# A change to a kernel

A Trainium2 kernel in raw Bass. Each change is traced through the code before it is run; then its result is given, and at the end why.

## The inputs

From the reference program:

~~~python
kernel_name = 'mk_adaln_d1_jaxref_r8_c516b9'
~~~

The reference program's inputs, by name, type and shape:

~~~text
L0_attn_x: float32 [2, 512, 256]
L0_attn_in_proj_w: float32 [1288, 256]
L0_attn_conv_w: float32 [768, 1, 4]
L0_attn_conv_b: float32 [768]
L0_attn_A_log: float32 [8]
L0_attn_D: float32 [8]
L0_attn_dt_bias: float32 [8]
L0_attn_norm_w: float32 [512]
L0_attn_out_proj_w: float32 [256, 512]
L0_ffn_Wg: float32 [256, 8]
L0_ffn_W1: float32 [8, 256, 352]
L0_ffn_W3: float32 [8, 256, 352]
L0_ffn_W2: float32 [8, 352, 256]
L0_ffn_sw1: float32 [256, 352]
L0_ffn_sw3: float32 [256, 352]
L0_ffn_sw2: float32 [352, 256]
L0_c: float32 [2, 256]
L0_wmod: float32 [256, 1536]
~~~

## The kernel

This version passes the check below. Parts that the changes do not touch are left out, as marked.

~~~python
from contextlib import ExitStack
import concourse.bass as bass
from concourse import mybir
P = 128
D = 256
KD = D // P
NB = 2
L = 512
NT = NB * L // P
TB = L // P
DI = 512
MD = DI // P
NH = 8
HD = DI // NH
NS = 128
Q = 64
NQ = P // Q
TAPS = 4
MC = MD + 2
DPROJ = 2 * DI + 2 * NS + NH
NE = 8
EB = 4
CAP = NB * L // NE
HID = 352
JH = 3
HJ = [0, P, HID - P]
DUP = HJ[1] + P - HJ[2]
EPS = 1e-5
C_CW = 0
C_CB = C_CW + MC * TAPS
C_NW = C_CB + MC
C_D = C_NW + MD
C_AL = C_D + MD
C_DB = C_AL + NH
C_C = C_DB + NH
C_WG = C_C + KD * NB
NPACK = C_WG + KD * NE
SA, CA, GA, SB, CB, GB = range(6)
def build(nc, x, in_w, out_w, pack, wmod, w1, w3, w2, sw1, sw3, sw2, out):
    f32, bf16, i32 = mybir.dt.float32, mybir.dt.bfloat16, mybir.dt.int32
    ALU, ACT, AX = mybir.AluOpType, mybir.ActivationFunctionType, mybir.AxisListType
    mod_rows = nc.dram_tensor("mod_rows", (NB, 4, D), f32, kind="Internal").ap()
    xd = nc.dram_tensor("xd", (NE * CAP + NB * L, D), f32, kind="Internal").ap()
    oe = nc.dram_tensor("oe", (NE * CAP, D), f32, kind="Internal").ap()
    with ExitStack() as ctx:
        def sb(name, shape, dt=f32):
            return ctx.enter_context(nc.sbuf_tensor(name, shape, dt))
        def sem(name):
            return ctx.enter_context(nc.semaphore(name))
        ident = sb("ident", [P, P])
        ones = sb("ones", [P, P])
# ... lines 52 to 64 left out
        xs = sb("xs", [P, NT, D])
# ... lines 66 to 76 left out
        mrow = sb("mrow", [P, NB, 4, D])
        wog = sb("wog", [P, NB, MD, D])
# ... lines 79 to 84 left out
        mv2 = sb("mv2", [P, NT, 2])
        ve2 = sb("ve2", [P, NT])
        rstd2 = sb("rstd2", [P, NT])
        xn = sb("xn", [P, NT, D])
        h2 = xn
        cent = sb("cent", [P, D])
# ... lines 91 to 94 left out
        NDT = NT * NH
# ... lines 96 to 117 left out
        ydx = sb("ydx", [P, 2, MD, P])
        yg = sb("yg", [P, 2, MD, P])
        sq = sb("sq", [P, 2, MD, P])
        mrow_sb = ydx[0:NB, :, :, :].rearrange("b r m n -> b (r m n)").rearrange("b (q d) -> b q d", d=D)
        gside, gtest = (m[0:NB, :, :, :].rearrange("b r m n -> b (r m n)")
                        .rearrange("b (u s d) -> b u s d", u=2, s=2) for m in (yg, sq))
        rv = sb("rv", [P, NT])
        rr = sb("rr", [P, NT])
        h2T = hT
# ... lines 127 to 152 left out
        bank = [ctx.enter_context(nc.psum_tensor(f"bank{i}", [P, 512], f32))[:, :] for i in range(8)]
        SEG, XY, BG, YD, YOFF, MISC = 0, 2, 3, 4, 5, 7
        ST = [1, 6]
# ... lines 156 to 158 left out
        out_ps = bank[MISC][:, 0:D]
        small_ps = bank[ST[0]][:, 0:(2 + NQ) * TB * NH]
        ssq_ps = bank[MISC][:, 352:352 + NT]
        lg_ps = bank[MISC][:, 360:360 + NT * NE]
        pos_ps = bank[MISC][:, 424:424 + NT * NE]
        b_ps = bank[BG][:, 0:P]
        g_ps = bank[BG][:, P:P + Q]
        h2T_ps = bank[BG][:, 2 * P:4 * P]
# ... lines 167 to 180 left out
        s_al, s_xdd, s_sdec, s_yg = sem("a_masked"), sem("x_decayed"), sem("state_decayed"), sem("y_gated")
        s_rr, s_rstd2, s_shg, s_pad = sem("rrms"), sem("rstd2"), sem("shared_gated"), sem("w2_pads")
        s_sc, s_hT, s_tap, s_xc, s_zs = sem("silu_c"), sem("hT"), sem("first_tap"), sem("conv_silu"), sem("z_silu")
        s_mraw, s_dec, s_l, s_btok = sem("mod_rows_raw"), sem("decays"), sem("decay_matrix"), sem("b_tokens")
        s_sq, s_h2T = sem("y_squared"), sem("h2T")
        s_sg, s_xdT, s_ex = sem("up_silu"), sem("slots_T"), sem("gate_exp")
        s_vc = sem("vector_chain")
        s_ve, s_xn, s_mcol, s_conv = sem("variance"), sem("x_normed"), sem("mod_cols"), sem("conv_done")
        s_nabs, s_dt, s_wog = sem("neg_abs"), sem("time_steps"), sem("wo_gated")
        s_m, s_xdt, s_gm = sem("m_matrix"), sem("x_dt"), sem("g_masked")
        s_yoffe, s_y, s_st = sem("yoff_scaled"), sem("y_sum"), sem("states")
        s_ydx, s_rv, s_x1, s_ve2, s_h2 = sem("y_plus_dx"), sem("mean_square"), sem("x1"), sem("variance2"), sem("h2_rows")
        s_sh, s_oh, s_dest, s_gate = sem("logits_shifted"), sem("one_hot"), sem("slots"), sem("gates")
        s_act, s_oes, s_fin = sem("up_act"), sem("expert_rows"), sem("final_rows")
        p_mc, p_mt, p_hT, p_dt, p_proj = sem("p_mod_cols"), sem("p_mod_rows"), sem("p_hT"), sem("p_dt"), sem("p_proj")
        p_small, p_xtok, p_bg, p_seg = sem("p_small"), sem("p_x_tokens"), sem("p_b_g"), sem("p_seg")
        p_yd, p_yoff, p_st, p_yT, p_out = sem("p_y_diag"), sem("p_y_off"), sem("p_state"), sem("p_yT"), sem("p_out")
        p_h2T, p_lg, p_pos = sem("p_h2T"), sem("p_logits"), sem("p_positions")
        p_up, p_xdT, p_dn, p_sd = sem("p_up"), sem("p_slots_T"), sem("p_down"), sem("p_shared_down")
        block = ctx.enter_context(nc.Block())
        def tok(c):
            return slice(c * P, (c + 1) * P)
        def seq(b):
            return slice(b * L, (b + 1) * L)
        def decays_before(c, q):
            return NQ * c + q + 1 - (c // TB + 1)
        PROJ = [0, 1, MC, 2, 3, MC + 1, 4, 5, MC + 2, MC + 3]
        NPROJ = MC + MD
        def place(b, q):
            return b * NPROJ + PROJ.index(q)
        UPS = [("shared", b, j) for b in range(NB) for j in range(JH)] + [("expert", e, 0) for e in range(NE)]
        NSH = NB * JH
# ... lines 213 to 238 left out
            def load_expert(e):
                q = e % EB
                if e >= EB:
                    sp.wait_ge(p_dn, e - EB + 1)
                sp.dma_start(ew1[:, q, :, :], w1[e].rearrange("(k p) n -> p k n", p=P)).then_inc(s_ew[e], 16)
                sp.dma_start(ew3[:, q, :, :], w3[e].rearrange("(k p) n -> p k n", p=P)).then_inc(s_ew[e], 16)
                sp.dma_start(ew2[:, q, 0:2, :], w2[e, 0:2 * P, :].rearrange("(j p) n -> p j n", p=P)).then_inc(s_ew[e], 16)
                sp.dma_start(ew2[DUP:P, q, 2, :], w2[e, 2 * P:HID, :]).then_inc(s_ew[e], 16)
# ... lines 247 to 264 left out
        def _(pool):
            chained = [0]
            def then_wait(ins):
                chained[0] += 1
                ins.then_inc(s_pc, 1)
                pool.wait_ge(s_pc, chained[0])
# ... lines 271 to 325 left out
            def masked_a(c):
                if c >= 2:
                    pool.wait_ge(p_seg, c - 1)
                pool.tensor_tensor(al[:, c % 2, :, :], le[:, :].unsqueeze(1).to_broadcast([P, NH, Q]),
                                   a[:, c, :].unsqueeze(2).to_broadcast([P, NH, Q]), ALU.mult).then_inc(s_al, 1)
            def rest_decay(c):
                pool.wait_ge(s_xdt, c + 1)
                pool.wait_ge(s_dec, c // TB + 1)
                if c >= 2:
                    pool.wait_ge(p_st, NQ * (c - 1))
                pool.tensor_tensor(xdd[:, c % 2, :].rearrange("p (h d) -> p h d", h=NH),
                                   xdt[:, c % 2, :].rearrange("p (h d) -> p h d", h=NH),
                                   dec[:, c // TB, 1, c % TB, :].unsqueeze(2).to_broadcast([P, NH, HD]),
                                   ALU.mult).then_inc(s_xdd, 1)
            def decayed_state(c, q):
                if c % TB == 0 and q == 0:
                    return
                pool.wait_ge(s_st, NQ * c + q)
                before = st[:, c % 2, 0, :] if q else st[:, (c - 1) % 2, NQ - 1, :]
                pool.tensor_tensor(stdec[:, q, :].rearrange("p (h d) -> p h d", h=NH),
                                   before.rearrange("p (h d) -> p h d", h=NH),
                                   dec[:, c // TB, 2 + q, c % TB, :].unsqueeze(2).to_broadcast([P, NH, HD]),
                                   ALU.mult).then_inc(s_sdec, 1)
            def gated(c):
                pool.wait_ge(s_ydx, c + 1)
                pool.wait_ge(s_zs, MD * (c // TB + 1))
                if c >= 2:
                    pool.wait_ge(p_out, c - 1)
                pool.tensor_tensor(yg[:, c % 2, :, :], ydx[:, c % 2, :, :], zs[:, :, tok(c)], ALU.mult).then_inc(s_yg, 1)
# ... lines 355 to 359 left out
            def gated_shared_weights(b):
                pool.wait_ge(s_rowin, 16)
                pool.wait_ge(s_sh2, 32)
                pool.wait_ge(s_pad, 1)
                pool.tensor_tensor(shw2g[:, b, :, :], shw2[:, :, :],
                                   mrow[:, b, GB - GA, :].unsqueeze(1).to_broadcast([P, JH, D]),
                                   ALU.mult).then_inc(s_shg, 1)
            def rrms(c):
                pool.wait_ge(s_rv, c + 1)
                pool.tensor_tensor(rr[:, c:c + 1], rv[:, c:c + 1], neg_half[:, 0:1], ALU.pow).then_inc(s_rr, 1)
            def norm2(c):
                pool.wait_ge(s_ve2, c + 1)
                pool.tensor_tensor(rstd2[:, c:c + 1], ve2[:, c:c + 1], neg_half[:, 0:1], ALU.pow).then_inc(s_rstd2, 1)
            def scatter(b):
                pool.wait_ge(s_dest, b + 1)
                pool.wait_ge(s_zeroed, 16 * NE)
                for t in range(b * TB, (b + 1) * TB):
                    pool.indirect_dma_start(out=xd, out_offset=bass.IndirectOffsetOnAxis(ap=dest[:, t:t + 1], axis=0),
                                            in_=h2[:, t, :], in_offset=None).then_inc(s_scat, 16)
            for c in range(NT + 3):
                if c + 1 < NT:
                    rest_decay(c + 1)
                    decayed_state(c + 1, 0)
                if c + 2 < NT:
                    masked_a(c + 2)
                if 0 <= c - 2 < NT:
                    rrms(c - 2)
                if c + 1 < NT:
                    decayed_state(c + 1, 1)
                if 0 <= c - 1 < NT:
                    gated(c - 1)
                if 0 <= c - 2 < NT:
                    norm2(c - 2)
                if 2 <= c < 2 + NB:
                    gated_shared_weights(c - 2)
                if c == NT + 1:
                    scatter(0)
            scatter(1)
            pool.wait_ge(s_oeout, 16 * NE)
            for t in range(NT):
# ... lines 400 to 402 left out
        def _(act):
# ... lines 404 to 406 left out
            def hT_out(b):
                for k in range(KD):
                    act.wait_ge(p_hT, KD * b + k + 1)
                    act.activation(hT[:, k, seq(b)], bank[k], ACT.Identity,
                                   bias=mcol[:, (SA * NB + b) * KD + k:(SA * NB + b) * KD + k + 1],
                                   scale=mcol[:, (CA * NB + b) * KD + k:(CA * NB + b) * KD + k + 1]).then_inc(s_hT, 1)
            def first_tap(b, m):
                n, i = place(b, m), b * MC + m
                act.wait_ge(p_proj, n + 1)
                if i >= 3:
                    act.wait_ge(s_xc, i - 2)
                act.activation(acc[:, i % 3, :], bank[proj_bank[n % 4]], ACT.Identity,
                               bias=pk[:, C_CB + m:C_CB + m + 1],
                               scale=pk[:, C_CW + m * TAPS + TAPS - 1:C_CW + m * TAPS + TAPS]).then_inc(s_tap, 1)
            def conv_silu(i):
                b, m = divmod(i, MC)
                act.wait_ge(s_conv, i + 1)
                act.activation(xcT[:, m, seq(b)], acc[:, i % 3, :], ACT.Silu).then_inc(s_xc, 1)
            def z_silu(b, m):
                n = place(b, MC + m)
                act.wait_ge(p_proj, n + 1)
                act.activation(zs[:, m, seq(b)], bank[proj_bank[n % 4]], ACT.Silu).then_inc(s_zs, 1)
# ... lines 429 to 447 left out
            def decays(b):
                act.wait_ge(p_small, b + 1)
                act.activation(dec[:, b, :, :, :].rearrange("p q t h -> p (q t h)"), small_ps, ACT.Exp).then_inc(s_dec, 1)
            def decay_matrix(c):
                act.wait_ge(p_seg, c + 1)
                if c >= 2:
                    act.wait_ge(p_yd, c - 1)
                act.activation(lm[:, c % 2, :, :].rearrange("p h l -> p (h l)"),
                               bank[SEG], ACT.Exp).then_inc(s_l, 1)
            def b_tokens(c):
                act.wait_ge(p_bg, c + 1)
                if c >= 2:
                    act.wait_ge(p_st, NQ * (c - 1))
                act.activation(btok[:, c % 2, :], b_ps, ACT.Copy).then_inc(s_btok, 1)
            decays(0)
            b_tokens(0)
            decay_matrix(0)
            for c in range(NT + 4):
                if c + 1 < NT:
                    if (c + 1) % TB == 0:
                        decays((c + 1) // TB)
                    b_tokens(c + 1)
                    decay_matrix(c + 1)
                if 0 <= c - 1 < NT:
                    act.wait_ge(s_yg, c)
                    if c - 1 >= 2:
                        act.wait_ge(p_out, c - 2)
                    act.activation(sq[:, (c - 1) % 2, :, :].rearrange("p m n -> p (m n)"),
                                   yg[:, (c - 1) % 2, :, :].rearrange("p m n -> p (m n)"), ACT.Square).then_inc(s_sq, 1)
                if 0 <= c - 3 < NT:
                    t = c - 3
                    act.wait_ge(p_h2T, t + 1)
                    act.activation(h2T[:, :, tok(t)], h2T_ps.rearrange("p (k n) -> p k n", k=KD), ACT.Copy).then_inc(s_h2T, 1)
            def up_silu(u):
                kind, e, j = UPS[u]
                act.wait_ge(p_up, u + 1)
                if u >= 2:
                    act.wait_ge(s_act, u - 1)
                n = L if kind == "shared" else JH * P
                act.activation(sg[:, u % 2, 0:n], bank[up_bank[u % 2][0]][:, 0:n], ACT.Silu).then_inc(s_sg, 1)
            def slots_T(e):
                act.wait_ge(p_xdT, e + 1)
                if e >= 2:
                    act.wait_ge(p_up, NSH + e - 1)
                act.activation(xdT[:, e % 2, :, :].rearrange("p k n -> p (k n)"),
                               bank[xdT_bank[e % 2]][:, 0:KD * P], ACT.Copy).then_inc(s_xdT, 1)
            for u in range(NSH):
                up_silu(u)
            slots_T(0)
            for e in range(NE):
                if e + 1 < NE:
                    slots_T(e + 1)
                up_silu(NSH + e)
            act.wait_ge(s_sh, NB)
            act.activation(ex[:, :, :].rearrange("p t e -> p (t e)"), sh[:, :, :].rearrange("p t e -> p (t e)"),
                           ACT.Exp).then_inc(s_ex, 1)
        @block.vector
        def _(dve):
            vec = nc.vector
            chained = [0]
            def then_wait(ins):
                chained[0] += 1
                ins.then_inc(s_vc, 1)
                dve.wait_ge(s_vc, chained[0])
# ... lines 512 to 525 left out
            def conv(b, m):
                n, i = place(b, m), b * MC + m
                dve.wait_ge(s_tap, i + 1)
                ps = bank[proj_bank[n % 4]]
                for s in range(1, TAPS):
                    w = C_CW + m * TAPS + TAPS - 1 - s
                    ins = vec.scalar_tensor_tensor(acc[:, i % 3, s:L], ps[:, 0:L - s], pk[:, w:w + 1],
                                                   acc[:, i % 3, s:L], ALU.mult, ALU.add)
                    if s < TAPS - 1:
                        then_wait(ins)
                ins.then_inc(s_conv, 1)
# ... lines 537 to 571 left out
            def gated_out_weights(b):
                dve.wait_ge(s_rowin, 16)
                dve.wait_ge(s_wo, 16)
                for m in range(MD):
                    vec.scalar_tensor_tensor(wog[:, b, m, :], wo[:, m, :], pk[:, C_NW + m:C_NW + m + 1],
                                             mrow[:, b, 0, :], ALU.mult, ALU.mult).then_inc(s_wog, 1)
            def x_dt(c):
                dve.wait_ge(p_xtok, c + 1)
                if c >= 2:
                    dve.wait_ge(p_yd, c - 1)
                    dve.wait_ge(s_xdd, c - 1)
                vec.tensor_tensor(xdt[:, c % 2, :].rearrange("p (h d) -> p h d", h=NH),
                                  bank[XY].rearrange("p (h d) -> p h d", h=NH),
                                  dt[:, c, :].unsqueeze(2).to_broadcast([P, NH, HD]), ALU.mult).then_inc(s_xdt, 1)
            def g_masked(c):
                dve.wait_ge(s_btok, c + 1)
                vec.tensor_tensor(gm[:, c % 2, :], g_ps, le[:, :], ALU.mult).then_inc(s_gm, 1)
            def m_matrix(c):
                dve.wait_ge(s_l, c + 1)
                dve.wait_ge(s_gm, c + 1)
                vec.tensor_tensor(lm[:, c % 2, :, :], lm[:, c % 2, :, :],
                                  gm[:, c % 2, :].unsqueeze(1).to_broadcast([P, NH, Q]), ALU.mult).then_inc(s_m, 1)
            def y_sum(c):
                dve.wait_ge(p_yoff, c + 1)
                dve.wait_ge(s_dec, c // TB + 1)
                vec.tensor_tensor(yoff.rearrange("p (h d) -> p h d", h=NH),
                                  bank[YOFF].rearrange("p (h d) -> p h d", h=NH),
                                  dec[:, c // TB, 0, c % TB, :].unsqueeze(2).to_broadcast([P, NH, HD]),
                                  ALU.mult).then_inc(s_yoffe, 1)
                dve.wait_ge(s_yoffe, c + 1)
                dve.wait_ge(p_yd, c + 1)
                if c >= 2:
                    dve.wait_ge(p_yT, c - 1)
                vec.tensor_tensor(y[:, c % 2, :], yoff, bank[YD], ALU.add).then_inc(s_y, 1)
            def state(c, q):
                dve.wait_ge(p_st, NQ * c + q + 1)
                if c >= 2:
                    dve.wait_ge(p_yoff, c - 1)
                if c % TB == 0 and q == 0:
                    vec.tensor_copy(st[:, c % 2, q, :], bank[ST[q]]).then_inc(s_st, 1)
                    return
                dve.wait_ge(s_sdec, decays_before(c, q))
                vec.tensor_tensor(st[:, c % 2, q, :], stdec[:, q, :], bank[ST[q]], ALU.add).then_inc(s_st, 1)
            def y_plus_dx(c):
                dve.wait_ge(p_yT, c + 1)
                if c >= 2:
                    dve.wait_ge(s_yg, c - 1)
                for m in range(MD):
                    ins = vec.scalar_tensor_tensor(ydx[:, c % 2, m, :], xcT[:, m, tok(c)], pk[:, C_D + m:C_D + m + 1],
                                                   bank[XY][:, m * P:(m + 1) * P], ALU.mult, ALU.add)
                ins.then_inc(s_ydx, 1)
            def mean_square(t):
                dve.wait_ge(p_out, t + 1)
                vec.tensor_scalar(rv[:, t:t + 1], ssq_ps[:, t:t + 1], 1.0 / DI, EPS, ALU.mult, ALU.add).then_inc(s_rv, 1)
            def norm2(t):
                b = t // TB
                dve.wait_ge(s_rr, t + 1)
                vec.scalar_tensor_tensor(xs[:, t, :], out_ps, rr[:, t:t + 1], xs[:, t, :],
                                         ALU.mult, ALU.add).then_inc(s_x1, 1)
                dve.wait_ge(s_x1, t + 1)
                then_wait(vec.bn_stats(stats2[:, :], xs[:, t, :]))
                then_wait(vec.bn_aggr(mv2[:, t, :], stats2[:, :]))
                vec.tensor_scalar(ve2[:, t:t + 1], mv2[:, t, 1:2], EPS, None, ALU.add).then_inc(s_ve2, 1)
                then_wait(vec.scalar_tensor_tensor(cent[:, :], xs[:, t, :], mv2[:, t, 0:1], mrow[:, b, CB - GA, :],
                                                   ALU.subtract, ALU.mult))
                dve.wait_ge(s_rstd2, t + 1)
                vec.scalar_tensor_tensor(h2[:, t, :], cent[:, :], rstd2[:, t:t + 1], mrow[:, b, SB - GA, :],
                                         ALU.mult, ALU.add).then_inc(s_h2, 1)
            def route(b):
                ts, n = slice(b * TB, (b + 1) * TB), [P, TB, NE]
                lg = lg_ps.rearrange("p (t e) -> p t e", e=NE)[:, ts, :]
                dve.wait_ge(p_lg, (b + 1) * TB)
                then_wait(vec.tensor_reduce(mx[:, ts], lg, AX.X, ALU.max))
                ins = vec.tensor_tensor(sh[:, ts, :], lg, mx[:, ts].unsqueeze(2).to_broadcast(n), ALU.subtract)
                ins.then_inc(s_sh, 1)
                dve.wait_ge(s_sh, b + 1)
                then_wait(vec.scalar_tensor_tensor(cand[:, ts, :], sh[:, ts, :], 0.0, rank[:, :, :], ALU.is_ge, ALU.mult))
                then_wait(vec.tensor_reduce(best[:, ts], cand[:, ts, :], AX.X, ALU.max))
                then_wait(vec.tensor_tensor(oh[:, ts, :], cand[:, ts, :], best[:, ts].unsqueeze(2).to_broadcast(n), ALU.is_equal))
                for t in range(b * TB, (b + 1) * TB):
                    if t == 0:
                        ins = vec.memset(pre[:, 0, :], 0.0)
                    else:
                        ins = vec.tensor_tensor(pre[:, t, :], pre[:, t - 1, :], oh[:, t - 1, :], ALU.add)
                    if t % TB < TB - 1:
                        then_wait(ins)
                ins.then_inc(s_oh, 1)
                then_wait(vec.tensor_tensor(offs[:, ts, :], oh[:, ts, :], slot0[:, :, :], ALU.mult))
                then_wait(vec.tensor_reduce(off[:, ts], offs[:, ts, :], AX.X, ALU.add))
            def slots(b):
                ts = slice(b * TB, (b + 1) * TB)
                dve.wait_ge(p_pos, b + 1)
                then_wait(vec.tensor_tensor(cnts[:, ts, :], pos_ps.rearrange("p (t e) -> p t e", e=NE)[:, ts, :],
                                            oh[:, ts, :], ALU.mult))
                then_wait(vec.tensor_reduce(cnt[:, ts], cnts[:, ts, :], AX.X, ALU.add))
                vec.tensor_scalar(keep[:, ts], cnt[:, ts], float(CAP), None, ALU.is_le)
                then_wait(vec.tensor_tensor(flat[:, ts], cnt[:, ts], off[:, ts], ALU.add))
                then_wait(vec.tensor_tensor(dlt[:, ts], flat[:, ts], spill[:, ts], ALU.subtract))
                then_wait(vec.tensor_tensor(dlt[:, ts], dlt[:, ts], keep[:, ts], ALU.mult))
                vec.tensor_tensor(src[:, ts], flat[:, ts], keep[:, ts], ALU.mult)
                vec.tensor_tensor(dest[:, ts], dlt[:, ts], spill[:, ts], ALU.add).then_inc(s_dest, 1)
            dve.wait_ge(s_const, 1)
            x_dt(0)
            g_masked(0)
            state(0, 0)
            state(0, 1)
            for c in range(NT + 3):
                if c == NT:
                    route(0)
                if c == NT + 1:
                    slots(0)
                if c < NT:
                    m_matrix(c)
                if c + 1 < NT:
                    x_dt(c + 1)
                    g_masked(c + 1)
                if c < NT:
                    y_sum(c)
                if c < NB:
                    gated_out_weights(c)
                if c + 1 < NT:
                    state(c + 1, 0)
                if 0 <= c - 1 < NT:
                    y_plus_dx(c - 1)
                if 0 <= c - 2 < NT:
                    mean_square(c - 2)
                if c + 1 < NT:
                    state(c + 1, 1)
                if 0 <= c - 2 < NT:
                    norm2(c - 2)
            def up_act(u):
                kind, e, j = UPS[u]
                dve.wait_ge(s_sg, u + 1)
                g, w = bank[up_bank[u % 2][1]], sg[:, u % 2, :]
                if kind == "shared":
                    vec.tensor_tensor(shact[:, j, seq(e)], w, g, ALU.mult).then_inc(s_act, 1)
                else:
                    if e >= 2:
                        dve.wait_ge(p_dn, e - 1)
                    vec.tensor_tensor(eact[:, e % 2, :, :].rearrange("p j n -> p (j n)"), w[:, 0:JH * P],
                                      g[:, 0:JH * P], ALU.mult).then_inc(s_act, 1)
            route(1)
            slots(1)
            for u in range(NSH):
                up_act(u)
            for e in range(NE + 1):
                if e < NE:
# ... lines 719 to 722 left out
            dve.wait_ge(s_ex, 1)
            then_wait(vec.tensor_reduce(es[:, :], ex[:, :, :], AX.X, ALU.add))
            then_wait(vec.reciprocal(gate[:, :], es[:, :]))
            then_wait(vec.tensor_tensor(gate[:, :], gate[:, :], keep[:, :], ALU.mult))
# ... lines 727 to 734 left out
        def _(pe):
            mm = pe.matmul
            pe.wait_ge(s_sc, 1)
            def transposed_x(b):
                pe.wait_ge(s_xn, TB * (b + 1))
                for k in range(KD):
                    if b:
                        pe.wait_ge(s_hT, k + 1)
                    for i in range(TB):
                        ins = pe.transpose(bank[k][:, i * P:(i + 1) * P], xn[:, b * TB + i, k * P:(k + 1) * P], ident[:, :])
                    ins.then_inc(p_hT, 1)
            def wait_read(n):
                b, i = divmod(n, NPROJ)
                if PROJ[i] < MC:
                    pe.wait_ge(s_conv, b * MC + PROJ[i] + 1)
                else:
                    pe.wait_ge(s_zs, b * MD + PROJ[i] - MC + 1)
            def project(b, q):
                n = place(b, q)
                col = DI + q * P if q < MC else (q - MC) * P
                if n >= 4:
                    wait_read(n - 4)
                for k in range(KD):
                    ins = mm(bank[proj_bank[n % 4]], win[:, k, col:col + P], hT[:, k, seq(b)],
                             start=(k == 0), stop=(k == KD - 1))
                ins.then_inc(p_proj, 1)
# ... lines 761 to 791 left out
            def small(b):
                if b == 0:
                    pe.wait_ge(s_dt, 1)
                    pe.wait_ge(s_mraw, 2)
                else:
                    pe.wait_ge(s_st, NQ * (TB - 1) + 1)
                n = TB * NH
                rhs = a[:, b * TB:(b + 1) * TB, :].rearrange("p t h -> p (t h)")
                for q, lhs in enumerate((le2[:, :], gt2[:, :], half[:, 0, :], half[:, 1, :])):
                    ins = mm(small_ps[:, q * n:(q + 1) * n], lhs, rhs, start=True, stop=True)
                ins.then_inc(p_small, 1)
            def prep(c):
                b = c // TB
                pe.wait_ge(s_xc, MC * (b + 1))
                if c == 0:
                    for n in range(NB * NPROJ - 4, NB * NPROJ - 2):
                        wait_read(n)
                if c >= 1:
                    pe.wait_ge(s_xdt, c)
                if c >= 3:
                    pe.wait_ge(s_ydx, c - 2)
                for m in range(MD):
                    ins = pe.transpose(bank[XY][:, m * P:(m + 1) * P], xcT[:, m, tok(c)], ident[:, :])
                ins.then_inc(p_xtok, 1)
                if c >= 1:
                    pe.wait_ge(s_gm, c)
                if c >= 5:
                    pe.wait_ge(s_h2T, c - 4)
                pe.transpose(b_ps, xcT[:, MD, tok(c)], ident[:, :])
                for q in range(NQ):
                    cols = slice(c * P + q * Q, c * P + (q + 1) * Q)
                    ins = mm(g_ps[q * Q:(q + 1) * Q, :], xcT[:, MD, cols], xcT[:, MD + 1, cols], start=True, stop=True)
                ins.then_inc(p_bg, 1)
                pe.wait_ge(s_al, c + 1)
                if c >= 1:
                    pe.wait_ge(s_l, c)
                mm(bank[SEG], gt2[:, :], al[:, c % 2, :, :].rearrange("p h l -> p (h l)"),
                   start=True, stop=True).then_inc(p_seg, 1)
            def state_sums(c):
                pe.wait_ge(s_dec, c // TB + 1)
                pe.wait_ge(s_btok, c + 1)
                pe.wait_ge(s_xdd, c + 1)
                for q in range(NQ):
                    rows = slice(q * Q, (q + 1) * Q)
                    if c >= 1:
                        pe.wait_ge(s_st, NQ * (c - 1) + q + 1)
                    mm(bank[ST[q]], btok[rows, c % 2, :], xdd[rows, c % 2, :], start=True, stop=True).then_inc(p_st, 1)
            def scan(c):
                if c == 0:
                    for n in range(NB * NPROJ - 2, NB * NPROJ):
                        wait_read(n)
                else:
                    pe.wait_ge(s_y, c)
                for q in range(NQ):
                    rows = slice(q * Q, (q + 1) * Q)
                    pe.wait_ge(s_st, NQ * c + q + 1)
                    ins = mm(bank[YOFF][rows, :], xcT[:, MD + 1, c * P + q * Q:c * P + (q + 1) * Q], st[:, c % 2, q, :],
                             start=True, stop=True)
                ins.then_inc(p_yoff, 1)
                pe.wait_ge(s_m, c + 1)
                for q in range(NQ):
                    rows = slice(q * Q, (q + 1) * Q)
                    for h in range(NH):
                        ins = mm(bank[YD][rows, h * HD:(h + 1) * HD], lm[rows, c % 2, h, :],
                                 xdt[rows, c % 2, h * HD:(h + 1) * HD], start=True, stop=True)
                ins.then_inc(p_yd, 1)
            def y_transposed(c):
                pe.wait_ge(s_y, c + 1)
                pe.wait_ge(s_xdt, min(c + 3, NT))
                if c >= 1:
                    pe.wait_ge(s_ydx, c)
                for m in range(MD):
                    ins = pe.transpose(bank[XY][:, m * P:(m + 1) * P], y[:, c % 2, m * P:(m + 1) * P], ident[:, :])
                ins.then_inc(p_yT, 1)
            def out_project(c):
                b = c // TB
                pe.wait_ge(s_wog, MD * (b + 1))
                if c >= 1:
                    pe.wait_ge(s_x1, c)
                pe.wait_ge(s_yg, c + 1)
                for m in range(MD):
                    mm(out_ps, yg[:, c % 2, m, :], wog[:, b, m, :], start=(m == 0), stop=(m == MD - 1))
                pe.wait_ge(s_sq, c + 1)
                for m in range(MD):
                    ins = mm(ssq_ps[:, c:c + 1], sq[:, c % 2, m, :], ones[:, 0:1], start=(m == 0), stop=(m == MD - 1))
                ins.then_inc(p_out, 1)
            def h2_transposed(t):
                pe.wait_ge(s_h2, t + 1)
                pe.wait_ge(s_gm, min(t + 5, NT))
                if t >= 1:
                    pe.wait_ge(s_h2T, t)
                for k in range(KD):
                    ins = pe.transpose(h2T_ps[:, k * P:(k + 1) * P], h2[:, t, k * P:(k + 1) * P], ident[:, :])
                ins.then_inc(p_h2T, 1)
            def logits(t):
                pe.wait_ge(s_h2T, t + 1)
                pe.wait_ge(s_x1, min(t + 2, NT))
                if t == TB:
                    pe.wait_ge(s_oh, 1)
                elif t == TB + 1:
                    pe.wait_ge(s_dest, 1)
                for k in range(KD):
                    ins = mm(lg_ps[:, t * NE:(t + 1) * NE], h2T[:, k, tok(t)], pk[:, C_WG + k * NE:C_WG + (k + 1) * NE],
                             start=(k == 0), stop=(k == KD - 1))
                ins.then_inc(p_lg, 1)
            def positions(b):
                pe.wait_ge(s_oh, b + 1)
                pe.wait_ge(s_x1, NT - 1 + b)
                n = TB * NE
                ps = pos_ps[:, b * n:(b + 1) * n]
                ts = slice(b * TB, (b + 1) * TB)
                mm(ps, le_b[:, :], oh[:, ts, :].rearrange("p t e -> p (t e)"), start=True, stop=False)
                mm(ps, ones_b[:, :], pre[:, ts, :].rearrange("p t e -> p (t e)"), start=False, stop=True).then_inc(p_pos, 1)
            def up_shared(u):
                _, b, j = UPS[u]
                if u == 0:
                    pe.wait_ge(s_shw, 32)
                    pe.wait_ge(s_l, NT)
                if u == 1:
                    pe.wait_ge(s_y, NT)
                if u >= 2:
                    pe.wait_ge(s_act, u - 1)
                pe.wait_ge(s_h2T, TB * (b + 1))
                for q, w in enumerate((shw1, shw3)):
                    for k in range(KD):
                        ins = mm(bank[up_bank[u % 2][q]], w[:, k, HJ[j]:HJ[j] + P], h2T[:, k, seq(b)],
                                 start=(k == 0), stop=(k == KD - 1))
                ins.then_inc(p_up, 1)
            def slots_transposed(e):
                pe.wait_ge(s_xg, 16 * (e // 4 + 1))
                if e == 1:
                    pe.wait_ge(s_dest, NB)
                if e >= 2:
                    pe.wait_ge(s_xdT, e - 1)
                for k in range(KD):
                    ins = pe.transpose(bank[xdT_bank[e % 2]][:, k * P:(k + 1) * P],
                                       xg[:, e, k * P:(k + 1) * P], ident[:, :])
                ins.then_inc(p_xdT, 1)
            def up_expert(e):
                u = NSH + e
                pe.wait_ge(s_ew[e], 64)
                pe.wait_ge(s_xdT, e + 1)
                pe.wait_ge(s_act, u - 1)
                for q, w in enumerate((ew1, ew3)):
                    for j in range(JH):
                        for k in range(KD):
                            ins = mm(bank[up_bank[u % 2][q]][:, j * P:(j + 1) * P], w[:, e % EB, k, HJ[j]:HJ[j] + P],
                                     xdT[:, e % 2, k, :], start=(k == 0), stop=(k == KD - 1))
                ins.then_inc(p_up, 1)
            def down_expert(e):
                pe.wait_ge(s_act, NSH + e + 1)
                pe.wait_ge(s_pad, 1)
                if e >= 2:
                    pe.wait_ge(s_oes, e - 1)
                for j in range(JH):
                    ins = mm(bank[down_bank[e % 2]][:, 0:D], eact[:, e % 2, j, :], ew2[:, e % EB, j, :],
                             start=(j == 0), stop=(j == JH - 1))
                ins.then_inc(p_dn, 1)
            def down_shared(t):
                pe.wait_ge(s_shg, NB)
                pe.wait_ge(s_act, len(UPS))
                if t >= 4:
                    pe.wait_ge(s_fin, t - 3)
                for j in range(JH):
                    ins = mm(bank[sd_bank[t % 4]][:, 0:D], shact[:, j, tok(t)], shw2g[:, t // TB, j, :],
                             start=(j == 0), stop=(j == JH - 1))
                ins.then_inc(p_sd, 1)
            small(0)
            prep(0)
            state_sums(0)
            for c in range(NT + 4):
                if c + 1 < NT:
                    if (c + 1) % TB == 0:
                        small((c + 1) // TB)
                    prep(c + 1)
                if c < NT:
                    scan(c)
                if c + 1 < NT:
                    state_sums(c + 1)
                if 0 <= c - 1 < NT:
                    y_transposed(c - 1)
                if c == NT + 1:
                    positions(0)
                if 0 <= c - 4 < NT:
                    logits(c - 4)
                if 0 <= c - 2 < NT:
                    out_project(c - 2)
                if 0 <= c - 3 < NT:
                    h2_transposed(c - 3)
            positions(1)
            for u in range(NSH):
                up_shared(u)
            slots_transposed(0)
            for e in range(NE + 1):
# ... lines 986 to 993 left out
def kernel(L0_attn_x, L0_attn_in_proj_w, L0_attn_conv_w, L0_attn_conv_b, L0_attn_A_log, L0_attn_D,
# ... lines 995 to 999 left out
    def blocks(m):
        m = np.asarray(m)
        m = m.reshape(-1, P, int(np.prod(m.shape[1:])) if m.ndim > 1 else 1)
        return m.transpose(1, 0, 2).reshape(P, -1)
# ... lines 1004 to 1008 left out
    ins = {
        "x": L0_attn_x, "in_w": np.asarray(L0_attn_in_proj_w).T, "out_w": np.asarray(L0_attn_out_proj_w).T,
        "pack": pack, "wmod": L0_wmod, "w1": L0_ffn_W1, "w3": L0_ffn_W3, "w2": L0_ffn_W2,
        "sw1": L0_ffn_sw1, "sw3": L0_ffn_sw3, "sw2": L0_ffn_sw2,
    }
    nc = bacc.Bacc("TRN2", target_bir_lowering=False, num_devices=1)
    arrays, aps = {}, {}
    for name, value in ins.items():
        value = np.ascontiguousarray(value)
        arrays[f"in_{name}"] = value
        aps[name] = nc.dram_tensor(f"in_{name}", value.shape, mybir.dt.from_np(value.dtype), kind="ExternalInput").ap()
    aps["out"] = nc.dram_tensor("out_x", (NB, L, D), mybir.dt.float32, kind="ExternalOutput").ap()
# ... lines 1021 to 1023 left out
~~~

## The check

Each version is built for the chip and then run in the instruction-level simulator with its race detector on. The run must end, and the outputs must be finite and agree with the reference within bounds. A version can fail by a data race, a semaphore race, a deadlock, NaN or inf, wrong values, a read of memory that it has not written, or a refusal by the build. The simulator fills memory that was never written with NaN and refuses most reads of bytes that still belong to an earlier tile.

## Change 1, to the kernel above

~~~diff
--- before.py
+++ after.py
@@ -118,6 +118,7 @@
         ydx = sb("ydx", [P, 2, MD, P])
         yg = sb("yg", [P, 2, MD, P])
         sq = sb("sq", [P, 2, MD, P])
+        sqs = sb("sqs", [P, 2, P])
         mrow_sb = ydx[0:NB, :, :, :].rearrange("b r m n -> b (r m n)").rearrange("b (q d) -> b q d", d=D)
         gside, gtest = (m[0:NB, :, :, :].rearrange("b r m n -> b (r m n)")
                         .rearrange("b (u s d) -> b u s d", u=2, s=2) for m in (yg, sq))
@@ -160,7 +161,7 @@
         small_ps = bank[ST[0]][:, 0:(2 + NQ) * TB * NH]
         ssq_ps = bank[MISC][:, 352:352 + NT]
         lg_ps = bank[MISC][:, 360:360 + NT * NE]
-        pos_ps = bank[MISC][:, 424:424 + NT * NE]
+        pos_ps = bank[YD][:, 0:NT * NE]
         b_ps = bank[BG][:, 0:P]
         g_ps = bank[BG][:, P:P + Q]
         h2T_ps = bank[BG][:, 2 * P:4 * P]
@@ -189,12 +190,13 @@
         s_nabs, s_dt, s_wog = sem("neg_abs"), sem("time_steps"), sem("wo_gated")
         s_m, s_xdt, s_gm = sem("m_matrix"), sem("x_dt"), sem("g_masked")
         s_yoffe, s_y, s_st = sem("yoff_scaled"), sem("y_sum"), sem("states")
+        s_sqs, s_cent = sem("squares_summed"), sem("x_centred")
         s_ydx, s_rv, s_x1, s_ve2, s_h2 = sem("y_plus_dx"), sem("mean_square"), sem("x1"), sem("variance2"), sem("h2_rows")
         s_sh, s_oh, s_dest, s_gate = sem("logits_shifted"), sem("one_hot"), sem("slots"), sem("gates")
         s_act, s_oes, s_fin = sem("up_act"), sem("expert_rows"), sem("final_rows")
         p_mc, p_mt, p_hT, p_dt, p_proj = sem("p_mod_cols"), sem("p_mod_rows"), sem("p_hT"), sem("p_dt"), sem("p_proj")
         p_small, p_xtok, p_bg, p_seg = sem("p_small"), sem("p_x_tokens"), sem("p_b_g"), sem("p_seg")
-        p_yd, p_yoff, p_st, p_yT, p_out = sem("p_y_diag"), sem("p_y_off"), sem("p_state"), sem("p_yT"), sem("p_out")
+        p_yd, p_yoff, p_st, p_yT, p_ssq, p_out = sem("p_y_diag"), sem("p_y_off"), sem("p_state"), sem("p_yT"), sem("p_sum_squares"), sem("p_out")
         p_h2T, p_lg, p_pos = sem("p_h2T"), sem("p_logits"), sem("p_positions")
         p_up, p_xdT, p_dn, p_sd = sem("p_up"), sem("p_slots_T"), sem("p_down"), sem("p_shared_down")
         block = ctx.enter_context(nc.Block())
@@ -376,24 +378,27 @@
                 for t in range(b * TB, (b + 1) * TB):
                     pool.indirect_dma_start(out=xd, out_offset=bass.IndirectOffsetOnAxis(ap=dest[:, t:t + 1], axis=0),
                                             in_=h2[:, t, :], in_offset=None).then_inc(s_scat, 16)
-            for c in range(NT + 3):
+            for c in range(NT):
                 if c + 1 < NT:
                     rest_decay(c + 1)
                     decayed_state(c + 1, 0)
+                if c >= 2:
+                    rrms(c - 2)
                 if c + 2 < NT:
                     masked_a(c + 2)
-                if 0 <= c - 2 < NT:
-                    rrms(c - 2)
+                if c >= 2:
+                    norm2(c - 2)
+                if c >= 1:
+                    gated(c - 1)
                 if c + 1 < NT:
                     decayed_state(c + 1, 1)
-                if 0 <= c - 1 < NT:
-                    gated(c - 1)
-                if 0 <= c - 2 < NT:
-                    norm2(c - 2)
                 if 2 <= c < 2 + NB:
                     gated_shared_weights(c - 2)
-                if c == NT + 1:
-                    scatter(0)
+            gated(NT - 1)
+            for t in (NT - 2, NT - 1):
+                rrms(t)
+                norm2(t)
+            scatter(0)
             scatter(1)
             pool.wait_ge(s_oeout, 16 * NE)
             for t in range(NT):
@@ -459,25 +464,15 @@
                 if c >= 2:
                     act.wait_ge(p_st, NQ * (c - 1))
                 act.activation(btok[:, c % 2, :], b_ps, ACT.Copy).then_inc(s_btok, 1)
-            decays(0)
-            b_tokens(0)
-            decay_matrix(0)
-            for c in range(NT + 4):
-                if c + 1 < NT:
-                    if (c + 1) % TB == 0:
-                        decays((c + 1) // TB)
-                    b_tokens(c + 1)
-                    decay_matrix(c + 1)
-                if 0 <= c - 1 < NT:
-                    act.wait_ge(s_yg, c)
-                    if c - 1 >= 2:
-                        act.wait_ge(p_out, c - 2)
-                    act.activation(sq[:, (c - 1) % 2, :, :].rearrange("p m n -> p (m n)"),
-                                   yg[:, (c - 1) % 2, :, :].rearrange("p m n -> p (m n)"), ACT.Square).then_inc(s_sq, 1)
-                if 0 <= c - 3 < NT:
-                    t = c - 3
-                    act.wait_ge(p_h2T, t + 1)
-                    act.activation(h2T[:, :, tok(t)], h2T_ps.rearrange("p (k n) -> p k n", k=KD), ACT.Copy).then_inc(s_h2T, 1)
+            def y_squared(c):
+                act.wait_ge(s_yg, c + 1)
+                if c >= 2:
+                    act.wait_ge(s_sqs, c - 1)
+                act.activation(sq[:, c % 2, :, :].rearrange("p m n -> p (m n)"),
+                               yg[:, c % 2, :, :].rearrange("p m n -> p (m n)"), ACT.Square).then_inc(s_sq, 1)
+            def h2T_out(t):
+                act.wait_ge(p_h2T, t + 1)
+                act.activation(h2T[:, :, tok(t)], h2T_ps.rearrange("p (k n) -> p k n", k=KD), ACT.Copy).then_inc(s_h2T, 1)
             def up_silu(u):
                 kind, e, j = UPS[u]
                 act.wait_ge(p_up, u + 1)
@@ -491,7 +486,24 @@
                     act.wait_ge(p_up, NSH + e - 1)
                 act.activation(xdT[:, e % 2, :, :].rearrange("p k n -> p (k n)"),
                                bank[xdT_bank[e % 2]][:, 0:KD * P], ACT.Copy).then_inc(s_xdT, 1)
-            for u in range(NSH):
+            decays(0)
+            b_tokens(0)
+            decay_matrix(0)
+            for c in range(NT):
+                if c + 1 < NT:
+                    if (c + 1) % TB == 0:
+                        decays((c + 1) // TB)
+                    b_tokens(c + 1)
+                    decay_matrix(c + 1)
+                if c >= 3:
+                    h2T_out(c - 3)
+                if c >= 1:
+                    y_squared(c - 1)
+            y_squared(NT - 1)
+            for t in range(3):
+                up_silu(t)
+                h2T_out(NT - 3 + t)
+            for u in range(3, NSH):
                 up_silu(u)
             slots_T(0)
             for e in range(NE):
@@ -591,13 +603,14 @@
                 dve.wait_ge(s_gm, c + 1)
                 vec.tensor_tensor(lm[:, c % 2, :, :], lm[:, c % 2, :, :],
                                   gm[:, c % 2, :].unsqueeze(1).to_broadcast([P, NH, Q]), ALU.mult).then_inc(s_m, 1)
-            def y_sum(c):
+            def y_off(c):
                 dve.wait_ge(p_yoff, c + 1)
                 dve.wait_ge(s_dec, c // TB + 1)
                 vec.tensor_tensor(yoff.rearrange("p (h d) -> p h d", h=NH),
                                   bank[YOFF].rearrange("p (h d) -> p h d", h=NH),
                                   dec[:, c // TB, 0, c % TB, :].unsqueeze(2).to_broadcast([P, NH, HD]),
                                   ALU.mult).then_inc(s_yoffe, 1)
+            def y_sum(c):
                 dve.wait_ge(s_yoffe, c + 1)
                 dve.wait_ge(p_yd, c + 1)
                 if c >= 2:
@@ -620,11 +633,16 @@
                     ins = vec.scalar_tensor_tensor(ydx[:, c % 2, m, :], xcT[:, m, tok(c)], pk[:, C_D + m:C_D + m + 1],
                                                    bank[XY][:, m * P:(m + 1) * P], ALU.mult, ALU.add)
                 ins.then_inc(s_ydx, 1)
+            def squares_summed(t):
+                dve.wait_ge(s_sq, t + 1)
+                if t >= 2:
+                    dve.wait_ge(p_ssq, t - 1)
+                vec.tensor_reduce(sqs[:, t % 2, :], sq[:, t % 2, :, :].rearrange("p m n -> p n m"),
+                                  AX.X, ALU.add).then_inc(s_sqs, 1)
             def mean_square(t):
-                dve.wait_ge(p_out, t + 1)
+                dve.wait_ge(p_ssq, t + 1)
                 vec.tensor_scalar(rv[:, t:t + 1], ssq_ps[:, t:t + 1], 1.0 / DI, EPS, ALU.mult, ALU.add).then_inc(s_rv, 1)
-            def norm2(t):
-                b = t // TB
+            def x1_stats(t):
                 dve.wait_ge(s_rr, t + 1)
                 vec.scalar_tensor_tensor(xs[:, t, :], out_ps, rr[:, t:t + 1], xs[:, t, :],
                                          ALU.mult, ALU.add).then_inc(s_x1, 1)
@@ -632,10 +650,12 @@
                 then_wait(vec.bn_stats(stats2[:, :], xs[:, t, :]))
                 then_wait(vec.bn_aggr(mv2[:, t, :], stats2[:, :]))
                 vec.tensor_scalar(ve2[:, t:t + 1], mv2[:, t, 1:2], EPS, None, ALU.add).then_inc(s_ve2, 1)
-                then_wait(vec.scalar_tensor_tensor(cent[:, :], xs[:, t, :], mv2[:, t, 0:1], mrow[:, b, CB - GA, :],
-                                                   ALU.subtract, ALU.mult))
+                vec.scalar_tensor_tensor(cent[:, :], xs[:, t, :], mv2[:, t, 0:1], mrow[:, t // TB, CB - GA, :],
+                                         ALU.subtract, ALU.mult).then_inc(s_cent, 1)
+            def h2_rows(t):
+                dve.wait_ge(s_cent, t + 1)
                 dve.wait_ge(s_rstd2, t + 1)
-                vec.scalar_tensor_tensor(h2[:, t, :], cent[:, :], rstd2[:, t:t + 1], mrow[:, b, SB - GA, :],
+                vec.scalar_tensor_tensor(h2[:, t, :], cent[:, :], rstd2[:, t:t + 1], mrow[:, t // TB, SB - GA, :],
                                          ALU.mult, ALU.add).then_inc(s_h2, 1)
             def route(b):
                 ts, n = slice(b * TB, (b + 1) * TB), [P, TB, NE]
@@ -674,31 +694,29 @@
             x_dt(0)
             g_masked(0)
             state(0, 0)
-            state(0, 1)
-            for c in range(NT + 3):
-                if c == NT:
-                    route(0)
-                if c == NT + 1:
-                    slots(0)
-                if c < NT:
-                    m_matrix(c)
+            for c in range(NT):
+                m_matrix(c)
+                state(c, 1)
                 if c + 1 < NT:
                     x_dt(c + 1)
                     g_masked(c + 1)
-                if c < NT:
-                    y_sum(c)
+                if c >= 2:
+                    squares_summed(c - 2)
+                    mean_square(c - 2)
+                y_off(c)
+                if c >= 2:
+                    x1_stats(c - 2)
+                if c == NT - 1:
+                    route(0)
+                y_sum(c)
                 if c < NB:
                     gated_out_weights(c)
+                if c >= 1:
+                    y_plus_dx(c - 1)
                 if c + 1 < NT:
                     state(c + 1, 0)
-                if 0 <= c - 1 < NT:
-                    y_plus_dx(c - 1)
-                if 0 <= c - 2 < NT:
-                    mean_square(c - 2)
-                if c + 1 < NT:
-                    state(c + 1, 1)
-                if 0 <= c - 2 < NT:
-                    norm2(c - 2)
+                if c >= 2:
+                    h2_rows(c - 2)
             def up_act(u):
                 kind, e, j = UPS[u]
                 dve.wait_ge(s_sg, u + 1)
@@ -710,9 +728,18 @@
                         dve.wait_ge(p_dn, e - 1)
                     vec.tensor_tensor(eact[:, e % 2, :, :].rearrange("p j n -> p (j n)"), w[:, 0:JH * P],
                                       g[:, 0:JH * P], ALU.mult).then_inc(s_act, 1)
+            y_plus_dx(NT - 1)
+            for t in (NT - 2, NT - 1):
+                squares_summed(t)
+                mean_square(t)
+                x1_stats(t)
+                h2_rows(t)
+                if t == NT - 2:
+                    slots(0)
+                up_act(t - NT + 2)
             route(1)
             slots(1)
-            for u in range(NSH):
+            for u in range(2, NSH):
                 up_act(u)
             for e in range(NE + 1):
                 if e < NE:
@@ -836,19 +863,22 @@
                     if c >= 1:
                         pe.wait_ge(s_st, NQ * (c - 1) + q + 1)
                     mm(bank[ST[q]], btok[rows, c % 2, :], xdd[rows, c % 2, :], start=True, stop=True).then_inc(p_st, 1)
-            def scan(c):
+            def off_diagonal(c):
                 if c == 0:
                     for n in range(NB * NPROJ - 2, NB * NPROJ):
                         wait_read(n)
                 else:
-                    pe.wait_ge(s_y, c)
+                    pe.wait_ge(s_yoffe, c)
                 for q in range(NQ):
                     rows = slice(q * Q, (q + 1) * Q)
                     pe.wait_ge(s_st, NQ * c + q + 1)
                     ins = mm(bank[YOFF][rows, :], xcT[:, MD + 1, c * P + q * Q:c * P + (q + 1) * Q], st[:, c % 2, q, :],
                              start=True, stop=True)
                 ins.then_inc(p_yoff, 1)
+            def diagonal(c):
                 pe.wait_ge(s_m, c + 1)
+                if c >= 1:
+                    pe.wait_ge(s_y, c)
                 for q in range(NQ):
                     rows = slice(q * Q, (q + 1) * Q)
                     for h in range(NH):
@@ -870,11 +900,10 @@
                     pe.wait_ge(s_x1, c)
                 pe.wait_ge(s_yg, c + 1)
                 for m in range(MD):
-                    mm(out_ps, yg[:, c % 2, m, :], wog[:, b, m, :], start=(m == 0), stop=(m == MD - 1))
-                pe.wait_ge(s_sq, c + 1)
-                for m in range(MD):
-                    ins = mm(ssq_ps[:, c:c + 1], sq[:, c % 2, m, :], ones[:, 0:1], start=(m == 0), stop=(m == MD - 1))
+                    ins = mm(out_ps, yg[:, c % 2, m, :], wog[:, b, m, :], start=(m == 0), stop=(m == MD - 1))
                 ins.then_inc(p_out, 1)
+                pe.wait_ge(s_sqs, c + 1)
+                mm(ssq_ps[:, c:c + 1], sqs[:, c % 2, :], ones[:, 0:1], start=True, stop=True).then_inc(p_ssq, 1)
             def h2_transposed(t):
                 pe.wait_ge(s_h2, t + 1)
                 pe.wait_ge(s_gm, min(t + 5, NT))
@@ -886,17 +915,17 @@
             def logits(t):
                 pe.wait_ge(s_h2T, t + 1)
                 pe.wait_ge(s_x1, min(t + 2, NT))
-                if t == TB:
-                    pe.wait_ge(s_oh, 1)
-                elif t == TB + 1:
-                    pe.wait_ge(s_dest, 1)
+                if t >= TB:
+                    pe.wait_ge(s_sh, 1)
                 for k in range(KD):
                     ins = mm(lg_ps[:, t * NE:(t + 1) * NE], h2T[:, k, tok(t)], pk[:, C_WG + k * NE:C_WG + (k + 1) * NE],
                              start=(k == 0), stop=(k == KD - 1))
                 ins.then_inc(p_lg, 1)
             def positions(b):
                 pe.wait_ge(s_oh, b + 1)
-                pe.wait_ge(s_x1, NT - 1 + b)
+                pe.wait_ge(s_y, NT)
+                if b == 1:
+                    pe.wait_ge(s_dest, 1)
                 n = TB * NE
                 ps = pos_ps[:, b * n:(b + 1) * n]
                 ts = slice(b * TB, (b + 1) * TB)
@@ -959,27 +988,38 @@
             small(0)
             prep(0)
             state_sums(0)
-            for c in range(NT + 4):
+            for c in range(NT):
                 if c + 1 < NT:
                     if (c + 1) % TB == 0:
                         small((c + 1) // TB)
                     prep(c + 1)
-                if c < NT:
-                    scan(c)
+                if c >= 2:
+                    out_project(c - 2)
+                off_diagonal(c)
+                if c >= 3:
+                    h2_transposed(c - 3)
+                diagonal(c)
+                if c >= 1:
+                    y_transposed(c - 1)
                 if c + 1 < NT:
                     state_sums(c + 1)
-                if 0 <= c - 1 < NT:
-                    y_transposed(c - 1)
-                if c == NT + 1:
-                    positions(0)
-                if 0 <= c - 4 < NT:
-                    logits(c - 4)
-                if 0 <= c - 2 < NT:
-                    out_project(c - 2)
-                if 0 <= c - 3 < NT:
-                    h2_transposed(c - 3)
+                if c >= 3:
+                    logits(c - 3)
+            y_transposed(NT - 1)
+            out_project(NT - 2)
+            up_shared(0)
+            h2_transposed(NT - 3)
+            positions(0)
+            logits(NT - 3)
+            out_project(NT - 1)
+            h2_transposed(NT - 2)
+            up_shared(1)
+            logits(NT - 2)
+            h2_transposed(NT - 1)
+            logits(NT - 1)
+            up_shared(2)
             positions(1)
-            for u in range(NSH):
+            for u in range(3, NSH):
                 up_shared(u)
             slots_transposed(0)
             for e in range(NE + 1):
~~~

### Trace

**Step 1. The hunks, in order.**
- New SBUF `sqs` [P,2,P] f32, 1 KiB per partition; `pos_ps` moves from bank 7 (`MISC`) to bank 4 (`YD`).
- New semaphores `s_sqs`, `s_cent`, `p_ssq`.
- Pool: loop is now `range(NT)`; `rrms`, `norm2`, `gated` move; the last two chunks and `scatter(0)` follow the loop.
- ACT: `y_squared` (waits `s_sqs` instead of `p_out`) and `h2T_out` become functions; after the loop, `up_silu(0..2)` interleave with `h2T_out(5..7)`.
- DVE: `y_sum` splits into `y_off` and `y_sum`; `squares_summed` is new; `norm2` splits into `x1_stats` and `h2_rows`; the loop is reordered; tail has `slots(0)`, `up_act(0)`, `up_act(1)`.
- PE: `scan` splits into `off_diagonal` and `diagonal`; `p_out` now follows the `out_ps` group, and one matmul gives `ssq_ps` with `p_ssq`; `logits` and `positions` waits change; the tail interleaves `up_shared(0..2)`.

**Step 2. `sqs`: bytes, legality, reuse.** `squares_summed(t)` reduces `sq` rearranged "p m n -> p n m" over the innermost m, so `sqs[p,n]` sums 4 blocks, in f32. The matmul with `ones[:, 0:1]` then sums the partitions: [128,1] into `ssq_ps[:, c:c+1]`, the same total as before. PE waits `s_sqs, c + 1` before reading. Slot reuse at t=2 waits `p_ssq` 1. `sq` reuse: `y_squared(2)` waits `s_sqs` 1. The SBUF total cannot be formed, since allocations are left out; growth is 1 KiB.

**Step 3. Is `yg` overwritten while ACT squares it?** Formerly `p_out` came after the wait on `s_sq`; now it does not. `gated(2)` waits `p_out` 1 and `s_ydx` 3. `y_plus_dx(2)` is in DVE trip 3, behind `squares_summed(0)` of trip 2, which waits `s_sq` 1. At the end, `gated(7)` needs `y_plus_dx(7)`, behind `squares_summed(5)`, which waits `s_sq` 6. The order is therefore carried through `s_ydx`.

**Step 4. Bank 7: PE writes against DVE reads.** The Trainium skill's PSUM page says that two engines on one bank and quadrant collide even at different columns.
- Trip 5: `out_project(3)` waits `s_x1` 3; `mean_square(3)` waits `p_ssq` 4; `logits(2)` waits `s_x1` 4, so it follows the read of `out_ps` by `x1_stats(3)`.
- `route(0)` in DVE trip 7 reads `lg_ps` after `x1_stats(5)`. The next PE write there is `logits(4)`, which waits `s_sh` 1, signalled by the second and last `lg` read. `out_project(6)` is behind it on PE.
- Tail: `logits(5)` waits `s_x1` 7, `logits(6)` and `logits(7)` wait `s_x1` 8.

No unordered pair appears here.

**Step 5. Bank 4 with `pos_ps`.** `positions(0)` waits `s_oh` 1 and `s_y` 8, so the last `y_sum` has read `bank[YD]`. `positions(1)` waits `s_dest` 1, so `slots(0)` has finished reading. Its `start=True` clears bits only, not the data. Whether `up_bank` holds bank 4 is in lines left out; no guess is made.

**Step 6. The split vector functions.** `cent` is awaited by `dve.wait_ge(s_cent, t + 1)` in place of the chain. `y_sum` still waits `s_yoffe`; `off_diagonal(c)` waits `s_yoffe, c`, releasing bank 5; `diagonal(c)` waits `s_y, c`, releasing bank 4. `ssq` and `out_ps` reach `x1_stats` through `p_ssq`, `s_rv`, `s_rr`; the TensorE page states that matmuls complete in program order.

**Step 7. Main loop, can it stall?** Middle trip c=3. PE: `small(1)`, `prep(4)`, `out_project(1)`, `off_diagonal(3)`, `h2_transposed(0)`, `diagonal(3)`, `y_transposed(2)`, `state_sums(4)`, `logits(0)`. `out_project(1)` needs `s_sqs` 2, in DVE trip 3 after `x_dt(4)`, which needs only `prep(4)`. `s_sq` 2 comes from ACT trip 2 and `s_yg` 2 from Pool trip 2. Pool's `rrms(1)` follows `decayed_state(4, 0)`, which needs `s_st` 8 from `state(3, 1)`, earlier in that DVE trip. Trip 7: `logits(4)` needs `s_sh` 1; `route(0)` needs `p_lg` 4, from `logits(3)` in PE trip 6. The loop proceeds.

**Step 8. Tail, values by hand (NT=8).** PE after the loop: `y_transposed(7)`, `out_project(6)`, `up_shared(0)`, `h2_transposed(5)`, `positions(0)`, `logits(5)`, `out_project(7)`, `h2_transposed(6)`, `up_shared(1)`, `logits(6)`, `h2_transposed(7)`, `logits(7)`, `up_shared(2)`, `positions(1)`.
ACT after `y_squared(7)`: `up_silu(0)`, `h2T_out(5)`, `up_silu(1)`, `h2T_out(6)`, `up_silu(2)`, `h2T_out(7)`.
- `up_silu(0)` waits `p_up` 1: `up_shared(0)` has run. `h2T_out(5)` gives `s_h2T` 6, releasing `logits(5)`.
- DVE `slots(0)` has `p_pos` 1 and `up_act(0)` has `s_sg` 1; then `squares_summed(7)` gives `s_sqs` 8 for `out_project(7)`.
- `up_silu(1)` waits `p_up` 2: `up_shared(1)` precedes `logits(6)`. `h2T_out(6)` gives `s_h2T` 7, releasing `logits(6)` and `h2_transposed(7)`.
- `logits(7)` executes `pe.wait_ge(s_h2T, t + 1)`, that is 8.

**Step 9. Who raises `s_h2T` to 8?** Only `h2T_out(7)`, which in `for t in range(3): up_silu(t); h2T_out(NT - 3 + t)` comes after `up_silu(2)`. That runs `act.wait_ge(p_up, u + 1)` with value 3. The only increments of `p_up` so far are `up_shared(0)` and `up_shared(1)`, giving 2. The third is `up_shared(2)`, placed on PE after `logits(NT - 1)`. PE waits on ACT's later instruction and ACT waits on PE's later one. Each wait stands in its own engine's stream, so neither is passed. No other printed line increments `p_up` in time; the expert increments are later still.

**Step 10. The other engines.** DVE can finish `h2_rows(7)` and `up_act(1)`, then `route(1)` waits `p_lg` 8, which `logits(7)` never gives. Pool runs through `scatter(0)` and then stops in `scatter(1)` on `s_dest` 2. All four compute streams stay blocked.

**Step 11. Forecast.** The cycle of step 9 holds on every schedule, being fixed by program order and counts. The unseen `up_bank` leaves a possible conflict with `pos_ps`, ranked below it. The expected failure is a hang, PE at `s_h2T` ≥ 8 and ACT at `p_up` ≥ 3.

Verdict before the run: it deadlocks (chance of passing: 3 in 100).

### Result

The version deadlocked.

~~~text
DeadlockException: Deadlock detected!
simulate(): machine quiescent with 16 timeline(s) still parked — deadlock:
  Core 0: PE waits for ACT, ACT waits for PE.
  Core 0: PE is stuck at I-2034 (EventSemaphore, just before kernel.py:921): h2T (Sem157) is 7 and must be >= 8. ACT I-580 (Ac
~~~

## Trying a fix

Step 9 found this fault: PE's `h2T` at 7, needing 8, is `logits(NT - 1)`; the ACT part is cut. `up_shared(2)` must precede that wait. Moving it on PE matches the other two pairs and keeps ACT's interleaving; `up_shared(0)` and `up_shared(1)` already precede theirs.

~~~diff
--- before.py
+++ after.py
@@ -1017,6 +1017,6 @@
             logits(NT - 2)
             h2_transposed(NT - 1)
+            up_shared(2)
             logits(NT - 1)
-            up_shared(2)
             positions(1)
             for u in range(3, NSH):
~~~

`up_shared(2)` needs `s_act` 1 and `s_h2T` 4. `up_act(0)` needs only `s_sg` 1 and the work of `slots(0)`, all fed by earlier PE calls, so `p_up` reaches 3, `h2T_out(7)` follows and `s_h2T` reaches 8. No count or space changes. The remaining risk is a hidden race: the unprinted `up_bank` may share bank 4 with `pos_ps`, as `up_shared(1)` does not wait for `slots(0)`. Passing is still more likely. Chance of passing: 73 in 100.

The patched version passed the check.

The run confirms that the cycle is gone and that no second fault shows in the simulator; the patched version was not run on a chip. The patch cures the fault and keeps the interleaving. `logits(NT - 1)` now stands on PE behind `up_shared(2)`, but the wait there for `s_act` 1 is already met: `out_project(NT - 1)`, earlier on PE, waits `s_sqs` 8, and DVE runs `squares_summed(NT - 1)` after `up_act(0)`. ACT could be mended instead, with `h2T_out(NT - 1)` ahead of `up_silu(2)`.

The try is wrong that `up_shared(1)` does not wait for `slots(0)`: the same wait for `s_sqs` 8 stands ahead of it on PE, and `squares_summed(NT - 1)` follows `slots(0)` on DVE. A pair that depends on the unprinted `up_bank` is `up_shared(3)` and `slots(1)`: `up_shared(3)` follows `positions(1)` on PE, and its waits, `s_act` 2 and `s_h2T` 8, do not cover the read of `pos_ps` by `slots(1)`.

## Why change 1 failed

The rule, from the code: a wait blocks everything after it in its engine's stream, so two hand-ordered streams hang when each stops at a wait whose increment stands behind the other's wait. Their orders may differ otherwise: in the patched version PE raises `p_h2T` to 8 before `p_up` to 3, and ACT waits for them the other way round. Before the change there was no such cycle: PE ran every `logits` before any `up_shared`, and ACT every copy into `h2T` before any `up_silu`.

A chip would hang too (not run): the Trainium skill's page on debugging hangs lists unsatisfiable semaphore waits as a cause.

The trace in hindsight. Steps 8 and 9 decided it, with the right cause.

Step 7 has two false statements. It says of "`decayed_state(4, 0)`" that it "needs `s_st` 8"; but 4 % TB is 0 and q is 0, so the function returns before any wait. It says `x_dt(4)` "needs only `prep(4)`"; the code also waits `p_yd` 3 and `s_xdd` 3, both from earlier trips. Its conclusion stands, since the message places the stall after the main loop.

Step 5 left `up_bank` open because its lines are left out. The patched version differs only in where PE runs `up_shared(2)`, and it passed, so no conflict with `pos_ps` showed in the simulator. That does not settle the doubt for a chip.

To carry over. When work of two engines is interleaved in a hand-ordered tail, write both streams side by side with semaphore counts, and check that no wait needs an increment standing behind the other engine's blocked wait.
